# A change to a kernel

A Trainium2 kernel in raw Bass. Each change is traced through the code before it is run; then its result is given, and at the end why.

## The inputs

From the reference program:

~~~python
kernel_name = 'mk_macaron_d2_jaxref_r8_8a33c1'
~~~

The reference program's inputs, by name, type and shape:

~~~text
L0_attn_x: float32 [4, 512, 128]
L0_attn_in_proj_w: float32 [512, 128]
L0_attn_conv_w: float32 [256, 1, 4]
L0_attn_conv_b: float32 [256]
L0_attn_x_proj_w: float32 [33, 256]
L0_attn_dt_proj_w: float32 [256, 1]
L0_attn_dt_proj_b: float32 [256]
L0_attn_A_log: float32 [256, 16]
L0_attn_D: float32 [256]
L0_attn_out_proj_w: float32 [128, 256]
L0_ffn_w1_w: float32 [512, 128]
L0_ffn_w1_s: float32 [512]
L0_ffn_w2_w: float32 [512, 128]
L0_ffn_w2_s: float32 [512]
L0_ffn_h1_w: float32 [512, 512]
L0_ffn_h1_s: float32 [512]
L0_ffn_h2_w: float32 [512, 512]
L0_ffn_h2_s: float32 [512]
L0_ffn_w3_w: float32 [128, 512]
L0_ffn_w3_s: float32 [128]
L1_attn_Wq: float32 [128, 1024]
L1_attn_bq: float32 [1024]
L1_attn_Wkv: float32 [128, 256]
L1_attn_bkv: float32 [256]
L1_attn_Wo: float32 [1024, 128]
L1_ffn_gate_w: float32 [64, 128]
L1_ffn_gate_bias: float32 [64]
L1_ffn_Wg: float32 [64, 88, 128]
L1_ffn_Wu: float32 [64, 88, 128]
L1_ffn_Wd: float32 [64, 128, 88]
L1_ffn_Sg: float32 [176, 128]
L1_ffn_Su: float32 [176, 128]
L1_ffn_Sd: float32 [128, 176]
~~~

## The kernel

This version passes the check below. Parts that the changes do not touch are left out, as marked.

~~~python
from contextlib import ExitStack
import numpy as np
import concourse.bass as bass
from concourse import mybir
P = 128
T = 512
NB = 4
NT = T * NB
HID = 512
HC = HID // P
DS = 16
MC = 2
HEADS = 8
E, I = 64, 88
# ... lines 15 to 36 left out
def program(nc, d):
    ctx = ExitStack()
    with ctx:
        def keeper(stack):
            return lambda name, shape, dt=F32: stack.enter_context(nc.sbuf_tensor(name, shape, dt))
        def sem(name):
            return ctx.enter_context(nc.semaphore(name))
# ... lines 44 to 55 left out
        with ExitStack() as layer:
# ... lines 57 to 65 left out
            with ExitStack() as s:
                fb = keeper(s)
                m_raw = fb("m_raw", [P, 2 * T])
                dt_b = m_raw[:, :].rearrange("p (m t) -> p m t", m=MC)
# ... lines 70 to 74 left out
                xc = fb("xc", [P, MC, NT])
                sz = fb("sz", [P, MC, NT])
                dt = fb("dt", [P, MC, NT])
                du = fb("du", [P, MC, NT])
                g_hi = fb("g_hi", [P, MC, T], F32R)
                g_lo = fb("g_lo", [P, MC, T], F32R)
# ... lines 81 to 86 left out
        with ExitStack() as layer:
# ... lines 88 to 110 left out
            with ExitStack() as s:
                fb = keeper(s)
                xb_hi, xb_lo = fb("xb_hi", [P, T], F32R), fb("xb_lo", [P, T], F32R)
                k_hi, k_lo = fb("k_hi", [P, T], F32R), fb("k_lo", [P, T], F32R)
                v_hi, v_lo = fb("v_hi", [P, 4, P], F32R), fb("v_lo", [P, 4, P], F32R)
                kv32 = fb("kv32", [P, 2, T])
                q32 = fb("q32", [P, 2, T])
                q_hi, q_lo = fb("q_hi", [P, 2, T], F32R), fb("q_lo", [P, 2, T], F32R)
                p32 = fb("p32", [P, 4, T])
                pt_hi, pt_lo = fb("pt_hi", [P, 3, T], F32R), fb("pt_lo", [P, 3, T], F32R)
                o_hi, o_lo = fb("o_hi", [P, 2, T], F32R), fb("o_lo", [P, 2, T], F32R)
                st = fb("st", [P, 2, 4, 4])
                maskr, idr = fb("maskr", [P, P], F32R), fb("idr", [P, P], F32R)
        ps = ctx.enter_context(nc.psum_tensor("ps", [P, 8, T], F32))
        ident = const[:, K_ID:K_ID + P]
        loaded = sem("loaded")
        ffn_in = [sem(f"ffn_in{k}") for k in range(3)]
        ones_set = sem("ones_set")
        w_split = sem("w_split")
        w_hi_c = sem("w_hi_c")
        w_split_c = sem("w_split_c")
        stored = sem("stored")
        phase_end = sem("phase_end")
        a_in, a_hi, a_lo = sem("a_in"), sem("a_hi"), sem("a_lo")
        class Signals:
            def __init__(self, sems, base):
                self.sems, self.base = sems, base
            def __getitem__(self, name):
                return self.sems[name]
            def __call__(self, name, n):
# ... lines 141 to 147 stand in the diff
        F1, F2 = group("ffn", {"gate": 4 * NB, "up": 4 * NB, "silu": 4 * NB, "hidden": 4 * NB, "mid": 8 * NB, "gelu": 8 * NB,
                               "hid_hi": 12 * NB, "hid_lo": 12 * NB, "out": NB, "x_new": NB}, 2)
        E1, E2 = group("moe", {"raw_in0": 32 * PAIRS, "raw_in1": 32 * PAIRS, "small_in": 32, "small_hi": 2, "small_lo": 2,
# ... lines 151 to 163 stand in the diff
        def start_phase(eng, k):
            eng.wait_ge(phase_end, 4 * k)
        def cut(b):
            return slice(b * T, (b + 1) * T)
        def mm3(pe, out, w_hi, w_lo, x_hi, x_lo, start, stop):
            pe.matmul(out, w_hi, x_hi, start=start, stop=False, skip_group_check=True)
            pe.matmul(out, w_hi, x_lo, start=False, stop=False, skip_group_check=True)
            return pe.matmul(out, w_lo, x_hi, start=False, stop=stop, skip_group_check=True)
        def split_hi(act, hi, full):
            return act.activation(hi, full, ACT.Identity)
        def split_lo(eng, lo, full, hi):
            return eng.tensor_tensor(lo, full, hi.bitcast(F32), ALU.subtract)
        def ln_pe(pe, L):
            def mean(b):
                pe.matmul(ps[:, b, :], mean_w[:, :], x[:, cut(b)], start=True, stop=True).then_inc(L["mean"], 1)
            def var(b):
                pe.wait_ge(*L("squared", b + 1))
                pe.matmul(ps[:, 4 + b, :], mean_w[:, :], ln_t[:, cut(b)], start=True, stop=True).then_inc(L["var"], 1)
            mean(0)
            mean(1)
# ... lines 184 to 191 left out
        def ln_dve(dve, L):
# ... lines 193 to 195 left out
            def normalise(b):
                dve.wait_ge(*L("dev", b + 1))
                dve.reciprocal(ln_t[:, cut(b)], ln_t[:, cut(b)]).then_inc(L["inv"], 1)
                dve.wait_ge(*L("inv", b + 1))
# ... lines 200 to 233 left out
        def ffn_pe(pe, S, L):
            banks_free(pe, L)
            with pe.Fori(0, NB) as i:
                blk = bass.ds(i * T, T)
                pe.wait_ge(*L("xn_lo", i + 1))
                for o in range(HC):
# ... lines 240 to 242 left out
                    if o == 3:
                        pe.wait_ge(*S("x_new", i))
# ... lines 245 to 273 left out
                        act.activation(f_h[:, o, :], ps[:, bank + o, :], ACT.Gelu, scale=cols[:, c0 + o:c0 + o + 1]).then_inc(S["gelu"], 1)
        def ffn_dve(dve, S):
            def split(i, layer_, o):
                q = 4 * layer_ + o
                dve.tensor_copy(hid_hi[:, layer_, o, :], f_h[:, o, :]).then_inc(S["hid_hi"], 1)
                dve.wait_ge(*S("hid_hi", 12 * i + q + 1))
                split_lo(dve, hid_lo[:, layer_, o, :], f_h[:, o, :], hid_hi[:, layer_, o, :]).then_inc(S["hid_lo"], 1)
            with dve.Fori(0, NB) as i:
                blk = bass.ds(i * T, T)
                for o in range(HC):
                    dve.wait_ge(*S("up", 4 * i + o + 1))
                    dve.wait_ge(*S("silu", 4 * i + o + 1))
                    dve.scalar_tensor_tensor(f_h[:, o, :], ps[:, 4 + o, :], cols[:, C_W2 + o:C_W2 + o + 1], f_s[:, o, :],
                                             ALU.mult, ALU.mult).then_inc(S["hidden"], 1)
                    dve.wait_ge(*S("hidden", 4 * i + o + 1))
                    split(i, 0, o)
                for layer_ in (1, 2):
                    for o in range(HC):
                        dve.wait_ge(*S("gelu", 8 * i + 4 * (layer_ - 1) + o + 1))
                        split(i, layer_, o)
# ... lines 294 to 347 stand in the diff
        def mix_act(act):
# ... lines 349 to 367 stand in the diff
                    act.wait_ge(phase_end, 4)
                    act.activation(dt[:, m, blk], ps[:, 5, :], ACT.Identity, scale=cols[:, C_DTW + m:C_DTW + m + 1],
# ... lines 370 to 397 stand in the diff
            dve.tensor_copy(sel_bc[:, :, :], const[:, K_ID32:K_ID32 + 2 * DS].unsqueeze(2).broadcast_to([P, 2 * DS, P]))\
                .then_inc(M["sel_set"], 1)
# ... lines 400 to 466 stand in the diff
        def moe_pe(pe, S, L):
            pe.wait_ge(*S("small_lo", 1))
            banks_free(pe, L)
            for t in range(NTT):
                pe.wait_ge(*L("xn_lo", t // 4 + 1))
                tt = slice(t * P, (t + 1) * P)
                r = slice(S_R, S_R + E)
                out = ps[:, 6 + t // 8, (t % 8) * E:(t % 8 + 1) * E]
                pe.matmul(out, xn_hi[:, tt], sh[:, r], start=True, stop=False, skip_group_check=True)
                pe.matmul(out, xn_hi[:, tt], sl[:, r], start=False, stop=False, skip_group_check=True)
                last = pe.matmul(out, xn_lo[:, tt], sh[:, r], start=False, stop=True, skip_group_check=True)
                if t % 8 == 7:
                    last.then_inc(S["logits"], 1)
            pe.wait_ge(*S("small_lo", 2))
            def gate_up(t, gh, gl, uh, ul, b, rows_):
                pe.wait_ge(*S("silu", t))
                mm3(pe, ps[0:rows_, 4, :], gh, gl, xn_hi[:, cut(b)], xn_lo[:, cut(b)], True, True).then_inc(S["gate"], 1)
                pe.wait_ge(*S("gated", t))
                mm3(pe, ps[0:rows_, 5, :], uh, ul, xn_hi[:, cut(b)], xn_lo[:, cut(b)], True, True).then_inc(S["up"], 1)
            def down(t, dh, dl, b, start, stop, rows_):
# ... lines 487 to 496 left out
            def expert_gate_up(i, j):
                c, b = j // NB, j % NB
                t = PER * i + SHARED + j
                if b == 0:
                    pe.wait_ge(*S("w_lo", 4 * i + 2 * c + 1))
# ... lines 502 to 504 left out
            def expert_down(i, j, stop):
                c, b = j // NB, j % NB
                if b == 0:
                    pe.wait_ge(*S("w_lo", 4 * i + 2 * c + 2))
# ... lines 509 to 537 left out
        def moe_act_tiles(act, S):
# ... lines 539 to 542 left out
            def gate_up_high(i, c, read):
                act.wait_ge(*S(f"raw_in{c}", 32 * i + 32))
                act.wait_ge(*S("spread", read))
                act.activation(eh[:, c, 1:4, :], e_raw[:, c, 1:4, :], ACT.Identity).then_inc(S["w_hi"], 1)
            def down_high(i, c, read):
                act.wait_ge(*S("down", read))
                act.activation(eh[:, c, 0, :], e_raw[:, c, 0, :], ACT.Identity).then_inc(S["w_hi"], 1)
            def silu(t, buf, rows_):
                act.wait_ge(*S("gate", t + 1))
                if not (isinstance(t, int) and t < 4):
                    act.wait_ge(*S("gated", t - 3))
# ... lines 554 to 592 left out
        def moe_pool_tiles(pool, S):
            def gate_up_low(i, c):
                pool.wait_ge(*S("w_hi", 4 * i + 2 * c + 1))
                split_lo(pool, el[:, c, 1:3, :], e_raw[:, c, 1:3, :], eh[:, c, 1:3, :]).then_inc(S["w_lo"], 1)
            def down_low(i, c):
                pool.wait_ge(*S("w_hi", 4 * i + 2 * c + 2))
                split_lo(pool, el[:, c, 0, :], e_raw[:, c, 0, :], eh[:, c, 0, :]).then_inc(S["w_lo"], 1)
# ... lines 600 to 620 left out
        def moe_dve(dve, S):
# ... lines 622 to 648 left out
            one = [s_.unsqueeze(2) for s_ in small]
# ... lines 650 to 687 left out
            def gate(t, buf, rows_):
# ... lines 689 to 692 left out
                dve.tensor_tensor(e_p[0:rows_, buf % 2, :], e_s[0:rows_, buf, :], ps[0:rows_, 5, :], ALU.mult).then_inc(S["gated"], 1)
                dve.wait_ge(*S("gated", t + 1))
# ... lines 695 to 705 left out
            for b in range(NB):
                dve.wait_ge(*S("down", SHARED + PER * (PAIRS - 1) + NB + b + 1))
                dve.scalar_tensor_tensor(x[:, cut(b)], ps[:, b, :], 0.5, x[:, cut(b)], ALU.mult, ALU.add).then_inc(S["x_new"], 1)
        def moe_load_small(sp, S):
            sp.dma_start(s_raw[:, :], d["l1_small"]).then_inc(S["small_in"], 16)
            sp.dma_start(sd_raw[:, :, :], d["sd"]).then_inc(S["small_in"], 16)
        def moe_load(sp, S):
            def chunk(i, c):
                sp.dma_start(e_raw[:, c, 0:3, :], d["experts"][bass.ds(2 * i + c, 1)].rearrange("a p k n -> p (a k) n"))\
                    .then_inc(S[f"raw_in{c}"], 16)
                sp.dma_start(e_raw[:, c, 3, :], d["pick"][bass.ds(2 * i + c, 1)].rearrange("a p n -> p (a n)"))\
                    .then_inc(S[f"raw_in{c}"], 16)
            chunk(0, 0)
            chunk(0, 1)
            with sp.Fori(0, PAIRS - 1) as i:
                for c in range(2):
                    sp.wait_ge(*S("w_lo", 4 * i + 2 * c + 2))
                    chunk(i + 1, c)
        SCALE = float(P) ** -0.5
        S_AT = {0: (1, 384), 1: (2, 0), 2: (1, 0), 3: (0, 0)}
        PT_AT = {0: (3, 0), 1: (4, 0), 2: (2, 256), 3: (4, 384)}
        def scores_at(r):
            bank, lo = S_AT[r]
            return ps[:, bank, lo:lo + P * (r + 1)]
        S_BANKS = ((3,), (2, 0), (1,))
        PT_UNITS = ((3, 0, T), (4, 0, T), (2, 256, 256))
        PT_PART = {0: (0, 0), 1: (1, 0), 2: (2, 0), 3: (1, 384)}
        def pt_psum(unit):
            bank, lo, n = PT_UNITS[unit]
            return ps[:, bank, lo:lo + n]
        def pt_at(kb):
            bank, lo = PT_AT[kb]
# ... lines 738 to 752 stand in the diff
                        out = scores_at(r)
                        pe.matmul(out, q_hi[:, h % 2, q], k_hi[:, 0:n], start=True, stop=False, skip_group_check=True)
                        pe.matmul(out, q_hi[:, h % 2, q], k_lo[:, 0:n], start=False, stop=False, skip_group_check=True)
                        pe.matmul(out, q_lo[:, h % 2, q], k_hi[:, 0:n], start=False, stop=False, skip_group_check=True)
# ... lines 757 to 793 stand in the diff
                for t in range(4):
                    tt = slice(t * P, (t + 1) * P)
                    out = ps[:, 6, tt]
                    pe.matmul(out, xb_hi[:, tt], ah[:, w], start=True, stop=False, skip_group_check=True)
# ... lines 798 to 807 stand in the diff
                        q_proj(i, h + 1)
                    turn(i, h)
                    if h + 1 < HEADS:
                        score(i, h + 1)
                    if h:
                        out_proj(i, h - 1)
                    values(i, h)
                out_proj(i, HEADS - 1)
# ... lines 816 to 837 stand in the diff
                for h in range(HEADS):
                    if h:
                        o_high(h - 1)
# ... lines 841 to 848 stand in the diff
                o_high(HEADS - 1)
        def att_dve(dve, L):
            dve.tensor_copy(idr[:, :], ident).then_inc(A["mask"], 1)
            dve.tensor_copy(maskr[:, :], const[:, K_MASK:K_MASK + P]).then_inc(A["mask"], 1)
            pe_t = const[:, K_PE:K_PE + T]
# ... lines 854 to 880 stand in the diff
                maxima(0)
                for h in range(HEADS):
                    if h:
# ... lines 884 to 912 stand in the diff
        def _(sp):
            sp.dma_start(x[:, 0:T], d["x"][:, 0:T]).then_inc(loaded, 16)
            sp.dma_start(x[:, T:NT], d["x"][:, T:NT]).then_inc(loaded, 16)
            sp.dma_start(cols[:, :], d["cols"]).then_inc(loaded, 16)
            for k in range(3):
                w = slice(FFN_CUTS[k], FFN_CUTS[k + 1])
                sp.dma_start(w_raw[:, w], d["ffn"][:, w]).then_inc(ffn_in[k], 16)
            sp.dma_start(const[:, :], d["const"]).then_inc(loaded, 16)
            sp.dma_start(rows[:, :], d["rows"]).then_inc(loaded, 16)
            start_phase(sp, 1)
            sp.dma_start(m_raw[:, 0:NM], d["mixer"]).then_inc(M["raw_in"], 16)
            start_phase(sp, 3)
            moe_load_small(sp, E1)
            sp.dma_start(a_raw[:, :], d["attn"]).then_inc(a_in, 16)
            moe_load(sp, E1)
            start_phase(sp, 5)
            moe_load_small(sp, E2)
            moe_load(sp, E2)
            start_phase(sp, 6)
            sp.dma_start(d["out"], x[:, :]).then_inc(stored, 16)
            sp.wait_ge(stored, 16)
        @block.tensor
        def _(pe):
            pe.wait_ge(ones_set, 1)
            pe.wait_ge(loaded, 80)
            ln_pe(pe, LN[0])
            pe.wait_ge(w_split, 4)
            ffn_pe(pe, F1, LN[0])
            end_phase(pe)
            start_phase(pe, 1)
            ln_pe(pe, LN[1])
            mix_pe(pe, LN[1])
            end_phase(pe)
            start_phase(pe, 2)
            ln_pe(pe, LN[2])
            ffn_pe(pe, F2, LN[2])
            end_phase(pe)
            start_phase(pe, 3)
            ln_pe(pe, LN[3])
            moe_pe(pe, E1, LN[3])
            end_phase(pe)
            start_phase(pe, 4)
            ln_pe(pe, LN[4])
            att_pe(pe, LN[4])
            end_phase(pe)
            start_phase(pe, 5)
            ln_pe(pe, LN[5])
            moe_pe(pe, E2, LN[5])
            end_phase(pe)
        @block.scalar
        def _(act):
            act.wait_ge(loaded, 80)
            act.wait_ge(ones_set, 3)
            ln_act(act, LN[0])
            act.wait_ge(ffn_in[2], 16)
            split_hi(act, wh[:, W_H2:NW], w_raw[:, W_H2:NW]).then_inc(w_hi_c, 1)
# ... lines 969 to 975 stand in the diff
            end_phase(act)
            start_phase(act, 2)
            ln_act(act, LN[2])
            ffn_act(act, F2)
            end_phase(act)
            start_phase(act, 3)
            moe_act(act, E1)
            ln_act(act, LN[3])
            act.wait_ge(a_in, 16)
            split_hi(act, ah[:, :], a_raw[:, :]).then_inc(a_hi, 1)
            moe_act_tiles(act, E1)
            end_phase(act)
            start_phase(act, 4)
            ln_act(act, LN[4])
            att_act(act)
            end_phase(act)
            start_phase(act, 5)
            moe_act(act, E2)
            ln_act(act, LN[5])
            moe_act_tiles(act, E2)
            end_phase(act)
        @block.vector
        def _(dve):
            dve.memset(mean_w[:, :], 1.0 / P).then_inc(ones_set, 1)
            dve.wait_ge(loaded, 80)
            dve.tensor_scalar(w3_half[:, :], cols[:, C_W3:C_W3 + 1], 0.5, None, ALU.mult).then_inc(ones_set, 1)
            dve.memset(cols[:, C_EPS:C_EPS + 1], EPS).then_inc(ones_set, 1)
            dve.wait_ge(ones_set, 3)
            for k in range(2):
                w = slice(FFN_CUTS[k], FFN_CUTS[k + 1])
                dve.wait_ge(ffn_in[k], 16)
                dve.tensor_copy(wh[:, w], w_raw[:, w]).then_inc(w_split, 1)
                dve.wait_ge(w_split, 2 * k + 1)
                split_lo(dve, wl[:, w], w_raw[:, w], wh[:, w]).then_inc(w_split, 1)
            ln_dve(dve, LN[0])
            ffn_dve(dve, F1)
            end_phase(dve)
            start_phase(dve, 1)
            ln_dve(dve, LN[1])
            mix_dve(dve)
            end_phase(dve)
            start_phase(dve, 2)
            ln_dve(dve, LN[2])
            ffn_dve(dve, F2)
            end_phase(dve)
            start_phase(dve, 3)
            ln_dve(dve, LN[3])
            moe_dve(dve, E1)
            end_phase(dve)
            start_phase(dve, 4)
            ln_dve(dve, LN[4])
            att_dve(dve, LN[4])
            end_phase(dve)
            start_phase(dve, 5)
            ln_dve(dve, LN[5])
            moe_dve(dve, E2)
# ... lines 1032 to 1045 stand in the diff
            end_phase(pool)
            start_phase(pool, 2)
            ln_pool(pool, LN[2])
            end_phase(pool)
            start_phase(pool, 3)
            moe_pool(pool, E1)
            ln_pool(pool, LN[3])
            pool.wait_ge(a_hi, 1)
            split_lo(pool, al[:, :], a_raw[:, :], ah[:, :]).then_inc(a_lo, 1)
            moe_pool_tiles(pool, E1)
            end_phase(pool)
            start_phase(pool, 4)
            ln_pool(pool, LN[4])
            att_pool(pool)
            end_phase(pool)
            start_phase(pool, 5)
            moe_pool(pool, E2)
            ln_pool(pool, LN[5])
            moe_pool_tiles(pool, E2)
            end_phase(pool)
def constants():
# ... lines 1067 to 1080 left out
def kernel(**a):
    import concourse.bacc as bacc
    from concourse.bass_utils import run_bass_kernel_spmd
    a = {k: np.asarray(v) for k, v in a.items()}
# ... lines 1085 to 1109 left out
    arrays = {f"in_{k}": np.ascontiguousarray(v) for k, v in arrays.items()}
    nc = bacc.Bacc("TRN2", target_bir_lowering=False, num_devices=1)
    d = {k[3:]: nc.dram_tensor(k, v.shape, F32, kind="ExternalInput").ap() for k, v in arrays.items()}
# ... lines 1113 to 1116 left out
~~~

## The check

Each version is built for the chip and then run in the instruction-level simulator with its race detector on. The run must end, and the outputs must be finite and agree with the reference within bounds. A version can fail by a data race, a semaphore race, a deadlock, NaN or inf, wrong values, a read of memory that it has not written, or a refusal by the build. The simulator fills memory that was never written with NaN and refuses most reads of bytes that still belong to an earlier tile.

## Change 1, to the kernel above

~~~diff
--- before.py
+++ after.py
@@ -141,7 +141,9 @@
                 return self.sems[name], self.base[name] + n
         def group(tag, counts, runs):
             sems = {n: sem(f"{tag}_{n}") for n in counts}
-            return [Signals(sems, {n: k * c for n, c in counts.items()}) for k in range(runs)]
+            primed.extend(sems.values())
+            return [Signals(sems, {n: 1 + k * c for n, c in counts.items()}) for k in range(runs)]
+        primed = []
         TILES = 2 * NB + CH * NB
         ROUTE_STEPS = 26
         LN = group("ln", dict.fromkeys("mean centred squared var dev inv normed xn_hi xn_lo".split(), NB), 6)
@@ -151,13 +153,13 @@
                                "logits": 2, "scores": 2, "route": ROUTE_STEPS, "routed": 2, "rw_t": 4, "rwt": 4,
                                "spread": CH * NB, "w_hi": 2 * CH, "w_lo": 2 * CH, "x_new": NB}
                        | dict.fromkeys("gate up silu gated weighted h_hi h_lo down".split(), TILES), 2)
-        M = {n: sem(f"mix_{n}") for n in (
+        M, = group("mix", dict.fromkeys((
             "raw_in w_hi w_lo dt_w sel_set inproj zproj biased conv xc sz xc_hi xc_lo bcdt "
             "bc_hi bc_lo v nabs e ln dt du b_spread c_spread da db h c_copy hc y_sum ylin "
-            "gated g_hi g_lo out x_new aexp bc_zero dt_b").split()}
-        A = {n: sem(f"att_{n}") for n in (
+            "gated g_hi g_lo out x_new aexp bc_zero dt_b").split(), 0), 1)
+        A, = group("att", dict.fromkeys((
             "mask xb_hi xb_lo kv k32 k_hi k_lo v32 v_hi v_lo qp q32 q_hi q_lo s "
-            "mx nmx p inv pn pt pt_hi pt_lo o o_hi o_lo y x_new").split()}
+            "mx nmx p inv pn pt pt_hi pt_lo o o_hi o_lo y x_new").split(), 0), 1)
         block = ctx.enter_context(nc.Block())
         def end_phase(eng):
             eng.drain().then_inc(phase_end, 1)
@@ -294,54 +296,54 @@
                 dve.wait_ge(*S("out", i + 1))
                 dve.scalar_tensor_tensor(x[:, blk], ps[:, 3, :], w3_half[:, :], x[:, blk], ALU.mult, ALU.add).then_inc(S["x_new"], 1)
         def mix_pe(pe, L):
-            pe.wait_ge(M["w_lo"], 1)
+            pe.wait_ge(*M("w_lo", 1))
             banks_free(pe, L)
             with pe.Fori(0, NB) as i:
                 blk = bass.ds(i * T, T)
                 pe.wait_ge(*L("xn_lo", i + 1))
-                pe.wait_ge(M["conv"], 6 * i)
-                pe.wait_ge(M["sz"], 2 * i)
+                pe.wait_ge(*M("conv", 6 * i))
+                pe.wait_ge(*M("sz", 2 * i))
                 for o in range(2 * MC):
                     w = slice(M_IN + o * P, M_IN + (o + 1) * P)
                     mm3(pe, ps[:, o, :], mh[:, w], ml[:, w], xn_hi[:, blk], xn_lo[:, blk], True, True)\
                         .then_inc(M["inproj"] if o < MC else M["zproj"], 1)
                 for m in range(MC):
-                    pe.wait_ge(M["xc_lo"], 2 * i + m + 1)
+                    pe.wait_ge(*M("xc_lo", 2 * i + m + 1))
                     if m == 0:
-                        pe.wait_ge(M["dt_w"], 2)
-                        pe.wait_ge(M["bc_lo"], i)
-                        pe.wait_ge(M["v"], 2 * i)
+                        pe.wait_ge(*M("dt_w", 2))
+                        pe.wait_ge(*M("bc_lo", i))
+                        pe.wait_ge(*M("v", 2 * i))
                     w = slice(M_X + 33 * m + 1, M_X + 33 * m + 33)
                     mm3(pe, ps[0:2 * DS, 4, :], mh[:, w], ml[:, w], g_hi[:, m, :], g_lo[:, m, :], m == 0, m == MC - 1)
                     last = mm3(pe, ps[:, 5, :], dtw_hi[:, m, :], dtw_lo[:, m, :], g_hi[:, m, :], g_lo[:, m, :], m == 0, m == MC - 1)
                 last.then_inc(M["bcdt"], 1)
-            pe.wait_ge(M["v"], 2 * NB)
-            pe.wait_ge(M["sel_set"], 1)
-            pe.wait_ge(M["conv"], 6 * NB)
-            pe.wait_ge(M["sz"], 2 * NB)
-            pe.wait_ge(M["bc_lo"], NB)
-            pe.wait_ge(M["bc_zero"], 1)
+            pe.wait_ge(*M("v", 2 * NB))
+            pe.wait_ge(*M("sel_set", 1))
+            pe.wait_ge(*M("conv", 6 * NB))
+            pe.wait_ge(*M("sz", 2 * NB))
+            pe.wait_ge(*M("bc_lo", NB))
+            pe.wait_ge(*M("bc_zero", 1))
             with pe.Fori(0, NB) as i:
                 blk = bass.ds(i * T, T)
                 def spread(n):
-                    pe.wait_ge(M["db"], 32 * i + (2 * n - 2 if n >= 2 else 0))
+                    pe.wait_ge(*M("db", 32 * i + (2 * n - 2 if n >= 2 else 0)))
                     pe.matmul(ps[:, n % 2, :], sel_bc[:, n, :], bc[:, blk], start=True, stop=True).then_inc(M["b_spread"], 1)
-                    pe.wait_ge(M["c_copy"], 16 * i + (n - 1 if n >= 2 else 0))
+                    pe.wait_ge(*M("c_copy", 16 * i + (n - 1 if n >= 2 else 0)))
                     pe.matmul(ps[:, 2 + n % 2, :], sel_bc[:, DS + n, :], bc[:, blk], start=True, stop=True).then_inc(M["c_spread"], 1)
                 spread(0)
                 spread(1)
-                pe.wait_ge(M["ylin"], 2 * i)
+                pe.wait_ge(*M("ylin", 2 * i))
                 for n in range(DS):
                     for m in range(MC):
                         q = 2 * n + m
-                        pe.wait_ge(M["hc"], 32 * i + q + 1)
+                        pe.wait_ge(*M("hc", 32 * i + q + 1))
                         pe.matmul(ps[:, 4 + m, :], ident, m_hc[:, q % 2, :], start=(n == 0), stop=(n == DS - 1),
                                   skip_group_check=True).then_inc(M["y_sum"], 1)
                     if n + 2 < DS:
                         spread(n + 2)
-                pe.wait_ge(M["x_new"], i)
+                pe.wait_ge(*M("x_new", i))
                 for m in range(MC):
-                    pe.wait_ge(M["g_lo"], 2 * i + m + 1)
+                    pe.wait_ge(*M("g_lo", 2 * i + m + 1))
                     w = slice(M_OUT + m * P, M_OUT + (m + 1) * P)
                     last = mm3(pe, ps[:, 6, :], mh[:, w], ml[:, w], g_hi[:, m, :], g_lo[:, m, :], m == 0, m == MC - 1)
                 last.then_inc(M["out"], 1)
@@ -349,19 +351,19 @@
             with act.Fori(0, NB) as i:
                 blk = bass.ds(i * T, T)
                 for m in range(MC):
-                    act.wait_ge(M["inproj"], 2 * i + m + 1)
-                    act.wait_ge(M["xc"], 2 * i)
+                    act.wait_ge(*M("inproj", 2 * i + m + 1))
+                    act.wait_ge(*M("xc", 2 * i))
                     act.activation(m_y[:, m, :], ps[:, m, :], ACT.Identity, scale=cols[:, C_CONV + 4 * m + 3:C_CONV + 4 * m + 4],
                                    bias=cols[:, C_CB + m:C_CB + m + 1]).then_inc(M["biased"], 1)
                 for m in range(MC):
-                    act.wait_ge(M["zproj"], 2 * i + m + 1)
+                    act.wait_ge(*M("zproj", 2 * i + m + 1))
                     act.wait_ge(phase_end, 4)
                     act.activation(sz[:, m, blk], ps[:, 2 + m, :], ACT.Silu).then_inc(M["sz"], 1)
                 for m in range(MC):
-                    act.wait_ge(M["conv"], 6 * i + 3 * m + 3)
+                    act.wait_ge(*M("conv", 6 * i + 3 * m + 3))
                     act.wait_ge(phase_end, 4)
                     act.activation(xc[:, m, blk], m_y[:, m, :], ACT.Silu).then_inc(M["xc"], 1)
-                act.wait_ge(M["bcdt"], i + 1)
+                act.wait_ge(*M("bcdt", i + 1))
                 act.wait_ge(phase_end, 4)
                 act.activation(bc[0:2 * DS, blk], ps[0:2 * DS, 4, :], ACT.Identity).then_inc(M["bc_hi"], 1)
                 for m in range(MC):
@@ -370,28 +372,28 @@
                                    bias=cols[:, C_DTB + m:C_DTB + m + 1]).then_inc(M["v"], 1)
             act.activation(neg_a[:, :], cols[:, C_ALOG:C_ALOG + MC * DS], ACT.Exp).then_inc(M["aexp"], 1)
             for b in range(NB):
-                act.wait_ge(M["nabs"], b + 1)
+                act.wait_ge(*M("nabs", b + 1))
                 act.activation(du[:, :, cut(b)], du[:, :, cut(b)], ACT.Exp).then_inc(M["e"], 1)
             for b in range(NB):
-                act.wait_ge(M["e"], b + 1)
+                act.wait_ge(*M("e", b + 1))
                 act.activation(du[:, :, cut(b)], du[:, :, cut(b)], ACT.Ln, bias=1.0).then_inc(M["ln"], 1)
-            act.wait_ge(M["aexp"], 2)
+            act.wait_ge(*M("aexp", 2))
             with act.Fori(0, NB) as i:
-                act.wait_ge(M["dt_b"], i + 1)
+                act.wait_ge(*M("dt_b", i + 1))
                 for n in range(DS):
-                    act.wait_ge(M["c_spread"], 16 * i + n + 1)
-                    act.wait_ge(M["hc"], 32 * i + (2 * n - 2 if n >= 2 else 0))
+                    act.wait_ge(*M("c_spread", 16 * i + n + 1))
+                    act.wait_ge(*M("hc", 32 * i + (2 * n - 2 if n >= 2 else 0)))
                     act.activation(m_c[:, n % 2, :], ps[:, 2 + n % 2, :], ACT.Identity).then_inc(M["c_copy"], 1)
                     for m in range(MC):
                         q = 2 * n + m
-                        act.wait_ge(M["h"], 32 * i + (q - 1 if q >= 2 else 0))
+                        act.wait_ge(*M("h", 32 * i + (q - 1 if q >= 2 else 0)))
                         act.activation(m_da[:, q % 2, :], dt_b[:, m, :], ACT.Exp,
                                        scale=neg_a[:, m * DS + n:m * DS + n + 1]).then_inc(M["da"], 1)
                 for m in range(MC):
-                    act.wait_ge(M["gated"], 2 * i + m + 1)
+                    act.wait_ge(*M("gated", 2 * i + m + 1))
                     split_hi(act, g_hi[:, m, :], m_y[:, m, :]).then_inc(M["g_hi"], 1)
         def mix_dve(dve):
-            dve.wait_ge(M["w_lo"], 1)
+            dve.wait_ge(*M("w_lo", 1))
             for half, (src, dst) in enumerate(((mh, dtw_hi), (ml, dtw_lo))):
                 v = src[:, M_X:M_X + 66].rearrange("p (m c) -> p m c", m=MC)[:, :, 0:1].bitcast(F32)
                 dve.tensor_copy(dst[:, :, :], v.broadcast_to([P, MC, P])).then_inc(M["dt_w"], 1)
@@ -400,67 +402,67 @@
             with dve.Fori(0, NB) as i:
                 blk = bass.ds(i * T, T)
                 for m in range(MC):
-                    dve.wait_ge(M["biased"], 2 * i + m + 1)
+                    dve.wait_ge(*M("biased", 2 * i + m + 1))
                     for s_, j in enumerate((2, 1, 0)):
                         back = 3 - j
-                        dve.wait_ge(M["conv"], 6 * i + 3 * m + s_)
+                        dve.wait_ge(*M("conv", 6 * i + 3 * m + s_))
                         dve.scalar_tensor_tensor(m_y[:, m, back:T], ps[:, m, 0:T - back], cols[:, C_CONV + 4 * m + j:C_CONV + 4 * m + j + 1],
                                                  m_y[:, m, back:T], ALU.mult, ALU.add).then_inc(M["conv"], 1)
                 for m in range(MC):
-                    dve.wait_ge(M["xc"], 2 * i + m + 1)
-                    dve.wait_ge(M["bcdt"], i)
+                    dve.wait_ge(*M("xc", 2 * i + m + 1))
+                    dve.wait_ge(*M("bcdt", i))
                     dve.tensor_copy(g_hi[:, m, :], xc[:, m, blk]).then_inc(M["xc_hi"], 1)
-                    dve.wait_ge(M["xc_hi"], 2 * i + m + 1)
+                    dve.wait_ge(*M("xc_hi", 2 * i + m + 1))
                     split_lo(dve, g_lo[:, m, :], xc[:, m, blk], g_hi[:, m, :]).then_inc(M["xc_lo"], 1)
-                dve.wait_ge(M["bc_hi"], i + 1)
+                dve.wait_ge(*M("bc_hi", i + 1))
                 split_lo(dve, bc[2 * DS:4 * DS, blk], ps[0:2 * DS, 4, :], bc[0:2 * DS, blk]).then_inc(M["bc_lo"], 1)
-            dve.wait_ge(M["v"], 2 * NB)
+            dve.wait_ge(*M("v", 2 * NB))
             for b in range(NB):
                 dve.scalar_tensor_tensor(du[:, :, cut(b)], dt[:, :, cut(b)], -1.0, dt[:, :, cut(b)], ALU.mult, ALU.min).then_inc(M["nabs"], 1)
-            dve.wait_ge(M["aexp"], 1)
+            dve.wait_ge(*M("aexp", 1))
             dve.tensor_scalar(neg_a[:, :], neg_a[:, :], -1.0, None, ALU.mult).then_inc(M["aexp"], 1)
             for b in range(NB):
-                dve.wait_ge(M["ln"], b + 1)
+                dve.wait_ge(*M("ln", b + 1))
                 dve.scalar_tensor_tensor(dt[:, :, cut(b)], dt[:, :, cut(b)], 0.0, du[:, :, cut(b)], ALU.max, ALU.add).then_inc(M["dt"], 1)
-                dve.wait_ge(M["dt"], b + 1)
+                dve.wait_ge(*M("dt", b + 1))
                 dve.tensor_tensor(du[:, :, cut(b)], dt[:, :, cut(b)], xc[:, :, cut(b)], ALU.mult).then_inc(M["du"], 1)
-            dve.wait_ge(M["du"], NB)
+            dve.wait_ge(*M("du", NB))
             with dve.Fori(0, NB) as i:
                 blk = bass.ds(i * T, T)
                 def input_term(q):
                     n, m = q // 2, q % 2
-                    dve.wait_ge(M["h"], 32 * i + max(q - 1, 0))
-                    dve.wait_ge(M["b_spread"], 16 * i + n + 1)
+                    dve.wait_ge(*M("h", 32 * i + max(q - 1, 0)))
+                    dve.wait_ge(*M("b_spread", 16 * i + n + 1))
                     dve.tensor_tensor(m_db[:, q % 2, :], du[:, m, blk], ps[:, n % 2, :], ALU.mult).then_inc(M["db"], 1)
                 dve.tensor_copy(dt_b, dt[:, :, blk]).then_inc(M["dt_b"], 1)
                 input_term(0)
                 for q in range(2 * DS):
                     if q + 1 < 2 * DS:
                         input_term(q + 1)
-                    dve.wait_ge(M["da"], 32 * i + q + 1)
-                    dve.wait_ge(M["db"], 32 * i + q + 1)
-                    dve.wait_ge(M["hc"], 32 * i + (q - 1 if q >= 2 else 0))
+                    dve.wait_ge(*M("da", 32 * i + q + 1))
+                    dve.wait_ge(*M("db", 32 * i + q + 1))
+                    dve.wait_ge(*M("hc", 32 * i + (q - 1 if q >= 2 else 0)))
                     dve.tensor_tensor_scan(m_h[:, q % 2, :], m_da[:, q % 2, :], m_db[:, q % 2, :], 0.0,
                                            ALU.mult, ALU.add).then_inc(M["h"], 1)
                 for m in range(MC):
-                    dve.wait_ge(M["y_sum"], 32 * i + 31 + m)
+                    dve.wait_ge(*M("y_sum", 32 * i + 31 + m))
                     dve.scalar_tensor_tensor(m_y[:, m, :], xc[:, m, blk], cols[:, C_D + m:C_D + m + 1], ps[:, 4 + m, :],
                                              ALU.mult, ALU.add).then_inc(M["ylin"], 1)
                 for m in range(MC):
-                    dve.wait_ge(M["ylin"], 2 * i + m + 1)
+                    dve.wait_ge(*M("ylin", 2 * i + m + 1))
                     dve.tensor_tensor(m_y[:, m, :], m_y[:, m, :], sz[:, m, blk], ALU.mult).then_inc(M["gated"], 1)
                 for m in range(MC):
-                    dve.wait_ge(M["g_hi"], 2 * i + m + 1)
+                    dve.wait_ge(*M("g_hi", 2 * i + m + 1))
                     split_lo(dve, g_lo[:, m, :], m_y[:, m, :], g_hi[:, m, :]).then_inc(M["g_lo"], 1)
-                dve.wait_ge(M["out"], i + 1)
+                dve.wait_ge(*M("out", i + 1))
                 dve.tensor_tensor(x[:, blk], x[:, blk], ps[:, 6, :], ALU.add).then_inc(M["x_new"], 1)
         def mix_pool(pool):
             with pool.Fori(0, NB) as i:
                 for q in range(2 * DS):
                     n = q // 2
-                    pool.wait_ge(M["h"], 32 * i + q + 1)
-                    pool.wait_ge(M["c_copy"], 16 * i + n + 1)
-                    pool.wait_ge(M["y_sum"], 32 * i + (q - 1 if q >= 2 else 0))
+                    pool.wait_ge(*M("h", 32 * i + q + 1))
+                    pool.wait_ge(*M("c_copy", 16 * i + n + 1))
+                    pool.wait_ge(*M("y_sum", 32 * i + (q - 1 if q >= 2 else 0)))
                     pool.tensor_tensor(m_hc[:, q % 2, :], m_h[:, q % 2, :], m_c[:, n % 2, :], ALU.mult).then_inc(M["hc"], 1)
         SHARED = 2 * NB
         PER = 2 * NB
@@ -738,15 +740,15 @@
             return ps[:, bank, lo:lo + T - P * kb]
         def att_pe(pe, L):
             def q_proj(i, h):
-                pe.wait_ge(A["q32"], 8 * i + h)
+                pe.wait_ge(*A("q32", 8 * i + h))
                 w = slice(A_Q + h * P, A_Q + (h + 1) * P)
                 mm3(pe, ps[:, 5, :], ah[:, w], al[:, w], xb_hi[:, :], xb_lo[:, :], True, True).then_inc(A["qp"], 1)
             def score(i, h):
-                pe.wait_ge(A["q_lo"], 8 * i + h + 1)
-                pe.wait_ge(A["p"], 4 * (8 * i + h))
+                pe.wait_ge(*A("q_lo", 8 * i + h + 1))
+                pe.wait_ge(*A("p", 4 * (8 * i + h)))
                 for bank, tiles in enumerate(S_BANKS):
                     if bank == 2:
-                        pe.wait_ge(A["pt_lo"], 3 * (8 * i + h))
+                        pe.wait_ge(*A("pt_lo", 3 * (8 * i + h)))
                     for r in tiles:
                         n = P * (r + 1)
                         q = slice(r * P, n)
@@ -757,37 +759,37 @@
                         last = pe.matmul(out[:, r * P:n], idr[:, :], maskr[:, :], start=False, stop=True, skip_group_check=True)
                     last.then_inc(A["s"], 1)
             def turn(i, h):
-                pe.wait_ge(A["pn"], 4 * (8 * i + h) + 4)
-                pe.wait_ge(A["pt_lo"], 3 * (8 * i + h))
+                pe.wait_ge(*A("pn", 4 * (8 * i + h) + 4))
+                pe.wait_ge(*A("pt_lo", 3 * (8 * i + h)))
                 for tiles in ((0,), (1, 3), (2,)):
                     for kb in tiles:
                         for r in range(kb, 4):
                             last = pe.transpose(pt_at(kb)[:, (r - kb) * P:(r - kb + 1) * P], p32[:, r, kb * P:(kb + 1) * P], ident)
                     last.then_inc(A["pt"], 1)
             def values(i, h):
-                pe.wait_ge(A["o_lo"], 8 * i + h)
+                pe.wait_ge(*A("o_lo", 8 * i + h))
                 for kb in range(4):
                     unit, lo = PT_PART[kb]
                     if kb < 3:
-                        pe.wait_ge(A["pt_lo"], 3 * (8 * i + h) + kb + 1)
+                        pe.wait_ge(*A("pt_lo", 3 * (8 * i + h) + kb + 1))
                     n = T - kb * P
                     last = mm3(pe, ps[:, 6, kb * P:T], v_hi[:, kb, :], v_lo[:, kb, :], pt_hi[:, unit, lo:lo + n],
                                pt_lo[:, unit, lo:lo + n], kb == 0, kb == 3)
                 last.then_inc(A["o"], 1)
             def out_proj(i, h):
-                pe.wait_ge(A["o_lo"], 8 * i + h + 1)
+                pe.wait_ge(*A("o_lo", 8 * i + h + 1))
                 if h == 0:
-                    pe.wait_ge(A["x_new"], i)
+                    pe.wait_ge(*A("x_new", i))
                 w = slice(A_O + h * P, A_O + (h + 1) * P)
                 mm3(pe, ps[:, 7, :], ah[:, w], al[:, w], o_hi[:, h % 2, :], o_lo[:, h % 2, :], h == 0, h == HEADS - 1)\
                     .then_inc(A["y"], 1)
-            pe.wait_ge(A["mask"], 2)
+            pe.wait_ge(*A("mask", 2))
             pe.wait_ge(a_lo, 1)
             banks_free(pe, L)
             with pe.Fori(0, NB) as i:
-                pe.wait_ge(A["xb_lo"], i + 1)
-                pe.wait_ge(A["q32"], 8 * i)
-                pe.wait_ge(A["o_lo"], 8 * i)
+                pe.wait_ge(*A("xb_lo", i + 1))
+                pe.wait_ge(*A("q32", 8 * i))
+                pe.wait_ge(*A("o_lo", 8 * i))
                 w = slice(A_K, A_K + P)
                 mm3(pe, ps[:, 5, :], ah[:, w], al[:, w], xb_hi[:, :], xb_lo[:, :], True, True).then_inc(A["kv"], 1)
                 w = slice(A_V, A_V + P)
@@ -798,10 +800,10 @@
                     pe.matmul(out, xb_hi[:, tt], al[:, w], start=False, stop=False, skip_group_check=True)
                     last = pe.matmul(out, xb_lo[:, tt], ah[:, w], start=False, stop=True, skip_group_check=True)
                 last.then_inc(A["kv"], 1)
-                pe.wait_ge(A["k32"], i + 1)
+                pe.wait_ge(*A("k32", i + 1))
                 q_proj(i, 0)
-                pe.wait_ge(A["k_lo"], i + 1)
-                pe.wait_ge(A["v_lo"], i + 1)
+                pe.wait_ge(*A("k_lo", i + 1))
+                pe.wait_ge(*A("v_lo", i + 1))
                 score(i, 0)
                 for h in range(HEADS):
                     if h + 1 < HEADS:
@@ -816,22 +818,22 @@
         def att_act(act):
             with act.Fori(0, NB) as i:
                 def q_high(h):
-                    act.wait_ge(A["q32"], 8 * i + h + 1)
-                    act.wait_ge(A["s"], 3 * (8 * i + (h - 1 if h >= 2 else 0)))
+                    act.wait_ge(*A("q32", 8 * i + h + 1))
+                    act.wait_ge(*A("s", 3 * (8 * i + (h - 1 if h >= 2 else 0))))
                     split_hi(act, q_hi[:, h % 2, :], q32[:, h % 2, :]).then_inc(A["q_hi"], 1)
                 def probs(h):
-                    act.wait_ge(A["nmx"], 8 * i + h + 1)
-                    act.wait_ge(A["pt"], 3 * (8 * i + h))
+                    act.wait_ge(*A("nmx", 8 * i + h + 1))
+                    act.wait_ge(*A("pt", 3 * (8 * i + h)))
                     for r in (3, 2, 0, 1):
                         act.activation(p32[:, r, 0:P * (r + 1)], scores_at(r), ACT.Exp, scale=SCALE, bias=st[:, h % 2, 1, r:r + 1],
                                        accum_out=st[:, h % 2, 2, r:r + 1]).then_inc(A["p"], 1)
                 def o_high(h):
-                    act.wait_ge(A["o"], 8 * i + h + 1)
-                    act.wait_ge(A["y"], 8 * i + (h - 1 if h >= 2 else 0))
+                    act.wait_ge(*A("o", 8 * i + h + 1))
+                    act.wait_ge(*A("y", 8 * i + (h - 1 if h >= 2 else 0)))
                     act.activation(o_hi[:, h % 2, :], ps[:, 6, :], ACT.Identity).then_inc(A["o_hi"], 1)
-                act.wait_ge(A["k32"], i + 1)
+                act.wait_ge(*A("k32", i + 1))
                 split_hi(act, k_hi[:, :], kv32[:, 0, :]).then_inc(A["k_hi"], 1)
-                act.wait_ge(A["v32"], i + 1)
+                act.wait_ge(*A("v32", i + 1))
                 act.activation(v_hi[:, :, :].rearrange("p t n -> p (t n)"), kv32[:, 1, :], ACT.Identity).then_inc(A["v_hi"], 1)
                 q_high(0)
                 probs(0)
@@ -841,8 +843,8 @@
                     if h + 1 < HEADS:
                         q_high(h + 1)
                     for unit, (_, _, n) in enumerate(PT_UNITS):
-                        act.wait_ge(A["pt"], 3 * (8 * i + h) + unit + 1)
-                        act.wait_ge(A["o"], 8 * i + h)
+                        act.wait_ge(*A("pt", 3 * (8 * i + h) + unit + 1))
+                        act.wait_ge(*A("o", 8 * i + h))
                         act.activation(pt_hi[:, unit, 0:n], pt_psum(unit), ACT.Identity).then_inc(A["pt_hi"], 1)
                     if h + 1 < HEADS:
                         probs(h + 1)
@@ -854,27 +856,27 @@
             with dve.Fori(0, NB) as i:
                 blk = bass.ds(i * T, T)
                 def q_full(h):
-                    dve.wait_ge(A["qp"], 8 * i + h + 1)
-                    dve.wait_ge(A["q_lo"], 8 * i + (h - 1 if h >= 2 else 0))
+                    dve.wait_ge(*A("qp", 8 * i + h + 1))
+                    dve.wait_ge(*A("q_lo", 8 * i + (h - 1 if h >= 2 else 0)))
                     dve.scalar_tensor_tensor(q32[:, h % 2, :], ps[:, 5, :], cols[:, C_BQ + h:C_BQ + h + 1], pe_t,
                                              ALU.add, ALU.add).then_inc(A["q32"], 1)
                 def maxima(h):
                     for r in (3, 2, 0, 1):
-                        dve.wait_ge(A["s"], 3 * (8 * i + h) + {3: 1, 2: 2, 0: 2, 1: 3}[r])
+                        dve.wait_ge(*A("s", 3 * (8 * i + h) + {3: 1, 2: 2, 0: 2, 1: 3}[r]))
                         dve.tensor_reduce(st[:, h % 2, 0, r:r + 1], scores_at(r), AX, ALU.max).then_inc(A["mx"], 1)
-                    dve.wait_ge(A["mx"], 4 * (8 * i + h) + 4)
+                    dve.wait_ge(*A("mx", 4 * (8 * i + h) + 4))
                     dve.tensor_scalar(st[:, h % 2, 1, :], st[:, h % 2, 0, :], -SCALE, None, ALU.mult).then_inc(A["nmx"], 1)
                 def o_low(h):
-                    dve.wait_ge(A["o_hi"], 8 * i + h + 1)
+                    dve.wait_ge(*A("o_hi", 8 * i + h + 1))
                     split_lo(dve, o_lo[:, h % 2, :], ps[:, 6, :], o_hi[:, h % 2, :]).then_inc(A["o_lo"], 1)
                 dve.wait_ge(*L("xn_lo", NB))
-                dve.wait_ge(A["qp"], 8 * i)
+                dve.wait_ge(*A("qp", 8 * i))
                 dve.tensor_copy(xb_hi[:, :], xn_hi[:, blk].bitcast(F32)).then_inc(A["xb_hi"], 1)
-                dve.wait_ge(A["xb_hi"], i + 1)
+                dve.wait_ge(*A("xb_hi", i + 1))
                 dve.tensor_copy(xb_lo[:, :], xn_lo[:, blk].bitcast(F32)).then_inc(A["xb_lo"], 1)
-                dve.wait_ge(A["kv"], 2 * i + 1)
+                dve.wait_ge(*A("kv", 2 * i + 1))
                 dve.scalar_tensor_tensor(kv32[:, 0, :], ps[:, 5, :], cols[:, C_BK:C_BK + 1], pe_t, ALU.add, ALU.add).then_inc(A["k32"], 1)
-                dve.wait_ge(A["kv"], 2 * i + 2)
+                dve.wait_ge(*A("kv", 2 * i + 2))
                 dve.tensor_tensor(kv32[:, 1, :].rearrange("p (t n) -> p t n", t=4), ps[:, 6, :].rearrange("p (t n) -> p t n", t=4),
                                   rows[:, R_BV:R_BV + P].unsqueeze(1).broadcast_to([P, 4, P]), ALU.add).then_inc(A["v32"], 1)
                 q_full(0)
@@ -884,29 +886,29 @@
                         o_low(h - 1)
                     if h + 1 < HEADS:
                         q_full(h + 1)
-                    dve.wait_ge(A["p"], 4 * (8 * i + h) + 4)
+                    dve.wait_ge(*A("p", 4 * (8 * i + h) + 4))
                     dve.reciprocal(st[:, h % 2, 3, :], st[:, h % 2, 2, :]).then_inc(A["inv"], 1)
-                    dve.wait_ge(A["inv"], 8 * i + h + 1)
+                    dve.wait_ge(*A("inv", 8 * i + h + 1))
                     for r in range(4):
                         n = P * (r + 1)
                         dve.tensor_scalar(p32[:, r, 0:n], p32[:, r, 0:n], st[:, h % 2, 3, r:r + 1], None, ALU.mult).then_inc(A["pn"], 1)
                     for unit, (_, _, n) in enumerate(PT_UNITS):
-                        dve.wait_ge(A["pt_hi"], 3 * (8 * i + h) + unit + 1)
+                        dve.wait_ge(*A("pt_hi", 3 * (8 * i + h) + unit + 1))
                         split_lo(dve, pt_lo[:, unit, 0:n], pt_psum(unit), pt_hi[:, unit, 0:n]).then_inc(A["pt_lo"], 1)
                     if h + 1 < HEADS:
                         maxima(h + 1)
                 o_low(HEADS - 1)
-                dve.wait_ge(A["y"], 8 * i + 8)
+                dve.wait_ge(*A("y", 8 * i + 8))
                 dve.tensor_tensor(x[:, blk], x[:, blk], ps[:, 7, :], ALU.add).then_inc(A["x_new"], 1)
         def att_pool(pool):
             with pool.Fori(0, NB) as i:
-                pool.wait_ge(A["k_hi"], i + 1)
+                pool.wait_ge(*A("k_hi", i + 1))
                 split_lo(pool, k_lo[:, :], kv32[:, 0, :], k_hi[:, :]).then_inc(A["k_lo"], 1)
-                pool.wait_ge(A["v_hi"], i + 1)
+                pool.wait_ge(*A("v_hi", i + 1))
                 split_lo(pool, v_lo[:, :, :].rearrange("p t n -> p (t n)"), kv32[:, 1, :],
                          v_hi[:, :, :].rearrange("p t n -> p (t n)")).then_inc(A["v_lo"], 1)
                 for h in range(HEADS):
-                    pool.wait_ge(A["q_hi"], 8 * i + h + 1)
+                    pool.wait_ge(*A("q_hi", 8 * i + h + 1))
                     split_lo(pool, q_lo[:, h % 2, :], q32[:, h % 2, :], q_hi[:, h % 2, :]).then_inc(A["q_lo"], 1)
         FFN_CUTS = (W_G, W_H1, W_H2, NW)
         @block.sync
@@ -969,7 +971,7 @@
             ffn_act(act, F1)
             end_phase(act)
             start_phase(act, 1)
-            act.wait_ge(M["raw_in"], 16)
+            act.wait_ge(*M("raw_in", 16))
             split_hi(act, mh[:, :], m_raw[:, 0:NM]).then_inc(M["w_hi"], 1)
             ln_act(act, LN[1])
             mix_act(act)
@@ -1032,14 +1034,16 @@
             end_phase(dve)
         @block.gpsimd
         def _(pool):
+            for signal in primed:
+                pool.sem_inc(signal, 1)
             ln_pool(pool, LN[0])
             pool.wait_ge(w_hi_c, 1)
             split_lo(pool, wl[:, W_H2:NW], w_raw[:, W_H2:NW], wh[:, W_H2:NW]).then_inc(w_split_c, 1)
             end_phase(pool)
             start_phase(pool, 1)
             pool.memset(bc[4 * DS:P, :].bitcast(F32), 0.0).then_inc(M["bc_zero"], 1)
-            pool.wait_ge(M["bc_zero"], 1)
-            pool.wait_ge(M["w_hi"], 1)
+            pool.wait_ge(*M("bc_zero", 1))
+            pool.wait_ge(*M("w_hi", 1))
             split_lo(pool, ml[:, :], m_raw[:, 0:NM], mh[:, :]).then_inc(M["w_lo"], 1)
             ln_pool(pool, LN[1])
             mix_pool(pool)
~~~

### Trace

**Step 1. The hunks in order.**
- `group`: every semaphore goes into `primed`; each base becomes `1 + k * c`.
- `M` and `A`: plain dicts become `Signals` with count 0 and one run, so their base is 1.
- `mix_pe`, `mix_act`, `mix_dve`, `mix_pool`: each `wait_ge(M[..], n)` becomes `wait_ge(*M(.., n))`, so each target rises by one.
- `att_pe`, `att_act`, `att_dve`, `att_pool`: the same for `A`.
- Scalar block: the `raw_in` wait goes from 16 to 17.
- Pool block: a loop of `pool.sem_inc(signal, 1)` over `primed` is put first; the `bc_zero` and `w_hi` waits go up by one.
- No buffer, PSUM bank, shape or index of data changes.

**Step 2. Names in `group`.** `primed.extend(...)` stands in the body of `group`, and `primed = []` comes after the `def` but before `LN = group(...)`. The closure finds it at the first call. `M, = group("mix", dict.fromkeys((...).split(), 0), 1)` gives a list of one and unpacks. `M["sz"]` still works for `then_inc`, through `__getitem__`. `M("sz", 2 * i)` returns the pair (semaphore, 1 + 2i), which is legal with a loop value as `L("xn_lo", i + 1)` already is. The names close.

**Step 3. Arithmetic of the targets.** With k = 0, `L("mean", 1)` is (mean, 2) where it was 1. For LN[1], NB = 4 and the base is 1 + 4 = 5. For E1, `raw_in0` at i = 0 asks 32 + 1 = 33: two DMA increments of 16 and the prime. At the last pair it is 32 * PAIRS + 1. For `M("raw_in", 16)` the target is 17. `M("conv", 6 * i)` at i = 0 asks 1, at i = 2 asks 13, at the end of the loop 25 for 24 increments. `A("p", 4 * (8 * i + h))` at i = 3, h = 7 asks 125 after 124 real increments. Each total is the old one plus the prime, so no target is out of reach.

**Step 4. Can it hang?** A first-trip wait that was 0 is now 1 and needs the prime. The loop is first on the Pool queue and carries no wait itself, so each prime arrives. Pool goes on to `ln_pool(pool, LN[0])` afterwards. No cycle is formed. In the printed lines, every wait on `M` or `A` was moved; for the left-out lines (88 to 110 and others) nothing can be said.

**Step 5. Can data be taken early?** A wait for 1 + n can hold at most one prime, so it holds at least n real increments of the semaphore. Where the order of the real increments was enough before, it still is. If the prime is late, the waiter only waits for the prime or for one more real increment. No read moves forward on that account, and no data race or wrong value follows directly.

**Step 6. Is it settled which increments meet a wait?** Before the change the printed multi-producer semaphores are ordered: `aexp` is raised by the scalar engine, and the vector engine does `wait_ge(M["aexp"], 1)` before its own increment. `phase_end` is raised by four engines, but `start_phase` holds each of them until the earlier four have come.

Now every grouped semaphore has a second producer, Pool. What orders `pool.sem_inc(mean, 1)` with the tensor engine's `.then_inc(L["mean"], 1)`? The tensor queue runs `wait_ge(ones_set, 1)`, `wait_ge(loaded, 80)`, then `ln_pe`. `ones_set` is raised by the vector engine (`dve.memset(mean_w...)`) and `loaded` by sync DMAs. None of these waits for Pool. The Trainium skill says the engines have their own instruction streams and meet only through semaphores, so program order on Pool gives nothing to the tensor engine.

**Step 7. First trips by hand.** `ln_pe` prints `mean(0)` then `mean(1)` with no wait between them and no wait on a primed semaphore inside `mean`. The semaphore `mean` therefore takes the prime loose against mean(0) and mean(1), with the last two in tensor order. A consumer's wait for the first block is `L("mean", 1)` = 2 (the waiting line itself is left out, but block 0's target follows from the base).
- Schedule A: prime, mean(0) → value 2, the wait is met.
- Schedule B: mean(0), mean(1) → value 2, the wait is met with no prime at all.

Two different sets meet the same wait. That is a wait that different increments can meet, even though both sets contain mean(0).

**Step 8. Does a late wait close it?** The sole candidates are `phase_end` and the chain of LN waits. `phase_end` is raised by Pool in `end_phase(pool)` after the primes, so `start_phase(eng, 1)` orders the primes before all of `M`, E1, `A` and later runs. Those groups close for phases 1 to 5. LN[0] and F1 run in phase 0, before any such wait. The chain cannot help `mean` either: the first `mean` increments precede every LN wait on the tensor queue. The suspicion stays open for LN[0].

**Step 9. Neighbouring cases.** `inv` in `normalise` is raised by the vector engine and waited on next by the same engine: block 0 asks 2, with one real increment possible, so the prime is always one of the two. That set is fixed. `hidden` and `hid_hi` in `ffn_dve` behave in the same way. Only producers that run two ahead, such as `mean`, give an ambiguous set.

**Step 10. DMA semaphores.** `raw_in`, `raw_in0`, `raw_in1` and `small_in` get a Pool increment of 1 beside DMA increments of 16. The Trainium skill's DMA page asks for a dedicated semaphore that is 0 at first DMA use and waits in multiples of 16. Here the value is 1 at first use and the targets are 17 and 33. The sums still need full increments (33 = 32 + 1), and `start_phase` puts the primes first, so no early landing follows. Whether the builder refuses the mix is not known from the lines.

**Step 11. Weighing.** Values and liveness hold on every schedule. The fault met first is the unordered priming: in phase 0, the Pool increment of `mean` against the tensor engine's increments, with the wait for 2 satisfiable in two ways. A race detector looks at ordering, not at the favourable timing of an early prime, so a semaphore race is the forecast. A pass remains possible if the detector credits only the observed order; a build refusal over the mixed DMA semaphores ranks below.

Verdict before the run: it fails with a semaphore race (chance of passing: 27 in 100).

### Result

The version failed with a semaphore race.

~~~text
SemaphoreRace: DVE (I-3935) waits for semaphore $113 ln_mean >= 2, which can be met by Pool (I-5722) (incremented it to 1), PE (I-166) (incremented it to 2) and also by PE (I-166) (incremented it to 2), PE (I-167) (incremented it to 3), PE (I-168) (incremented it to 4): on hardware the wait may pass after either.
~~~

## Trying a fix

Steps 6 and 7 found this fault. DVE's ln_mean >= 2 is met by Pool's prime I-5722 plus PE I-166, or by PE I-166, I-167 and I-168 without it. Phase 0 needs every prime ordered before the other engines' first grouped increments.

~~~diff
--- before.py
+++ after.py
@@ -132,4 +132,5 @@
         stored = sem("stored")
         phase_end = sem("phase_end")
+        armed = sem("armed")
         a_in, a_hi, a_lo = sem("a_in"), sem("a_hi"), sem("a_lo")
         class Signals:
@@ -936,4 +937,5 @@
         @block.tensor
         def _(pe):
+            pe.wait_ge(armed, 1)
             pe.wait_ge(ones_set, 1)
             pe.wait_ge(loaded, 80)
@@ -966,4 +968,5 @@
             act.wait_ge(loaded, 80)
             act.wait_ge(ones_set, 3)
+            act.wait_ge(armed, 1)
             ln_act(act, LN[0])
             act.wait_ge(ffn_in[2], 16)
@@ -1010,4 +1013,5 @@
                 dve.wait_ge(w_split, 2 * k + 1)
                 split_lo(dve, wl[:, w], w_raw[:, w], wh[:, w]).then_inc(w_split, 1)
+            dve.wait_ge(armed, 1)
             ln_dve(dve, LN[0])
             ffn_dve(dve, F1)
@@ -1037,4 +1041,5 @@
             for signal in primed:
                 pool.sem_inc(signal, 1)
+            pool.drain().then_inc(armed, 1)
             ln_pool(pool, LN[0])
             pool.wait_ge(w_hi_c, 1)
~~~

Pool raises armed after all primes, waiting for nobody, and the three engines wait for it before LN[0]. Each primed target then counts its prime in every order, and sync is already held by phase_end. One more semaphore is needed, likely within the 256 on the core, of which some are reserved. The remaining risks are a wait in a left-out line and a refusal of the primed DMA semaphores, which the first fault may have hidden. Chance of passing: 83 in 100.

The patched version passed the check.

The pass confirms that, with every prime ordered ahead of the grouped increments of the tensor, scalar and vector engines, the check finds no second fault; the patched version was not run on a chip. The patch cures the fault and keeps the new bases. It gives up the overlap of the priming loop with those engines' phase-0 normalisation. The scalar and vector waits and the `drain` were not tested alone, so their need is not proven. The sentence before the diff that phase 0 needs every prime ordered first is too wide: as Step 9 shows for `inv`, a wait that cannot be met without the prime needs no such order.

## Why change 1 failed

The rule is that different sets of increments must not be able to meet one wait: with equal increments, as the 1s of `mean` here, an increment that the wait did not count has to be ordered after the wait, or after the increments that it counted. Before the change the printed lines gave `mean` one producer, the tensor queue, and base 0. Later means were then ordered behind `mean(0)`. The prime was ordered after neither.

For this wait only the checker objects. Two increments with at most one prime contain at least one matmul increment, and the Trainium skill's TensorE page says matmuls complete in program order, so `mean(0)` is done either way. The failing version was not run on a chip.

The trace in hindsight. Steps 6 to 8 decided it. Step 7's Schedule A is the first set in the message, and Schedule B is the second set without its last entry. One sentence of Step 6 is too wide: "every grouped semaphore has a second producer, Pool" does not hold where Pool is the only printed producer, as for `M["hc"]`, `M["bc_zero"]` and `A["q_lo"]`, whose primes the Pool queue itself puts first. It holds for `mean`, so the forecast stands. Step 7 derived the waiting line from the base because that line is left out; the message confirms it as a DVE wait. Step 9's "Only producers that run two ahead" rests partly on unprinted lines.

The failing run settles Step 11's doubt whether the detector credits only the observed order: it does not. Step 10's doubt about DMA semaphores starting at 1 is settled for the build and simulator alone, since the patched version keeps those primes. The DMA page still asks for 0 at first DMA use, and neither version was run on a chip.

To carry over. When a change adds a second engine's increment to a semaphore to shift its base, check that no wait can be met by different sets of increments. It is enough that the other producers' increments come after the added one, or, as with `inv`, that too few of them can come before the wait to meet it alone. A later phase barrier does not cover the first phase.
